# A change to a kernel

A Trainium2 kernel in raw Bass. Each change is traced through the code before it is run; then its result is given, and at the end why.

## The inputs

From the reference program:

~~~python
kernel_name = 'mk_cond_resid_d4_seqx_r4_b1aca9'
~~~

The reference program's inputs, by name, type and shape:

~~~text
x: float32 [64, 64, 256]
cond_8: float32 [64, 8]
L0_cond_skill_gate: float32 [8, 256, 1024]
L0_cond_skill_up: float32 [8, 256, 1024]
L0_cond_skill_down: float32 [8, 1024, 256]
L0_cond_shared_gate: float32 [256, 1024]
L0_cond_shared_up: float32 [256, 1024]
L0_cond_shared_down: float32 [1024, 256]
L1_cond_weight: float32 [8, 256, 256]
L1_cond_mask: float32 [256, 256]
L1_cond_bias: float32 [256]
L2_cond_W_base: float32 [256, 256]
L2_cond_b_base: float32 [256]
L2_cond_As: float32 [8, 16, 256]
L2_cond_Bs: float32 [8, 256, 16]
L3_cond_W_up: float32 [8, 512, 256]
L3_cond_b_up: float32 [8, 512]
L3_cond_W_gate: float32 [8, 512, 256]
L3_cond_b_gate: float32 [8, 512]
L3_cond_W_down: float32 [8, 256, 512]
L3_cond_b_down: float32 [8, 256]
~~~

## The kernel

This version passes the check below. Parts that the changes do not touch are left out, as marked.

~~~python
from contextlib import ExitStack
import concourse.bass as bass
from concourse import mybir
F32 = mybir.dt.float32
F32R = mybir.dt.float32r
I32 = mybir.dt.int32
ALU = mybir.AluOpType
ACT = mybir.ActivationFunctionType
AX = mybir.AxisListType
P = 128
NB, S, D = 64, 64, 256
E = 8
DC = D // P
I0, I3 = 1024, 512
R, ALPHA = 16, 32.0
NSH = NB // 2
NR0 = (2 * NB + E) // 2
# ... lines 18 to 21 left out
NU = NSH // 2
TURNLESS = 2 * (EARLY - FIRST)
S0, S1 = EARLY, EARLY + NR0
# ... lines 25 to 31 stand in the diff
NRAW = 3
HALF0 = 3 * PIECE
EXP0 = 2 * HALF0
EXP3 = 3 * PIECE
L2AT = 0
# ... lines 37 to 44 stand in the diff
DMA_RING = 6144
def build(nc, x, xT, cond, condT, w0, w1, mask, b1, w2, b2, w3, b3, out):
    mixes = nc.dram_tensor("mixes", (WPIECES, P, NU * P), F32, kind="Internal").ap()
    x3 = nc.dram_tensor("x3", (NB, S, D), F32, kind="Internal").ap()
    with ExitStack() as ctx:
        def sb(name, shape, dt=F32):
            return ctx.enter_context(nc.sbuf_tensor(name, shape, dt))
        def sem(name):
            return ctx.enter_context(nc.semaphore(name))
        acc = sb("acc", [P, NB + 1, D])
        W = sb("W", [P, 2, 2 * EXP0], F32R)
        Wh, Wl = W[:, 0, :], W[:, 1, :]
        raw = sb("raw", [P, NRAW, PIECE])
        RS = sb("RS", [P, 4096], F32R)
        FS = sb("FS", [P, 2560])
        routing = sb("routing", [P, 1720])
        X1 = sb("X1", [P, 2 * D])
        yB = sb("yB", [P, 4 * NB], F32R)[:, :]
        ident = sb("ident", [P, P])
        one = sb("one", [P, 1])
        weight0 = sb("weight0", [P, NR0])
# ... lines 66 to 74 stand in the diff
        end3 = sb("end3", [1, E], I32)
        XSET = [RS[:, at:at + 1024] for at in (0, 3072)]
        xh = [[xs[:, 512 * p:512 * p + 256] for p in range(2)] for xs in XSET]
# ... lines 78 to 91 left out
        rsplit = [t[:, SPARE + 768:SPARE + 1024] for t in (Wh, Wl)]
        x2h, x2l = (Wl[:, MAT + 2 * D * k:MAT + 2 * D * (k + 1)] for k in range(2))
        kept, x3out = (raw[:, 2, 2 * D * k:2 * D * (k + 1)] for k in range(2))
# ... lines 95 to 108 stand in the diff
        passed = rt[:, 1100:1100 + 7 * NR0]
        ended = rt[:, 1600:1600 + NR0]
        x1, z = routing[:, 0:2 * D], routing[:, 2 * D:4 * D]
# ... lines 112 to 118 stand in the diff
        mix_ps = bank[4:6]
        pair_ps = bank[6]
        pair_out_ps = [pair_ps[:, D * p:D * (p + 1)] for p in range(2)]
# ... lines 122 to 124 left out
        up3_ps, gate3_ps, out3_ps = bank[0:2], bank[2:4], bank[6:8]
        turn3_ps, turnh_ps = bank[4], bank[5]
        first_in = [sem(f"first_in{i}") for i in range(6)]
# ... lines 128 to 134 stand in the diff
        mixed_in = [sem(f"mixed_in{k}") for k in range(2)]
        mixed_out = [sem(f"mixed_out{k}") for k in range(2)]
        spilled = [sem(f"spilled{k}") for k in range(NSTAGE)]
# ... lines 138 to 141 left out
        route_read = sem("route_read")
        tables_ready = sem("tables_ready")
# ... lines 144 to 146 left out
        primed, up_pre, gate_pre, out_pre = sem("primed"), sem("up_pre"), sem("gate_pre"), sem("out_pre")
# ... lines 148 to 155 left out
        cross_done, join_step, x1_done, t1_done = sem("cross_done"), sem("join_step"), sem("x1_done"), sem("t1_done")
        x1t_done, l1_done = sem("x1t_done"), sem("l1_done")
        z_done, kept_done, t2_done = sem("z_done"), sem("kept_done"), sem("t2_done")
        x2h_done, x2l_done, base_done = sem("x2h_done"), sem("x2l_done"), sem("base_done")
        ranks_done, turnr_done = sem("ranks_done"), sem("turnr_done")
# ... lines 161 to 166 stand in the diff
        silu_done, hid3_done, turnh_done = sem("silu_done"), sem("hid3_done"), sem("turnh_done")
        h3h_done, h3l_done = sem("h3h_done"), sem("h3l_done")
# ... lines 169 to 174 stand in the diff
        @block.sync
        def _(sp):
            def load_x(g, p, slot=None):
                for j in range(2):
# ... lines 179 to 182 left out
                    dst = xraw[p].rearrange("p (c j s) -> p c j s", c=DC, j=2)[:, :, j, :]
                    sp.dma_start(dst, xT[bass.ds(b, 1)].rearrange("a p c s -> p (a c) s")).then_inc(xraw_in[p], 16)
            def home_x(pair):
                for j in range(2):
                    src = x.rearrange("(t j) s d -> t j s d", j=2)[bass.ds(2 * pair, 2), j]
                    sp.dma_start(acc[S * j:S * (j + 1), bass.ds(2 * pair, 2), :],
                                 src.rearrange("t s d -> s t d")).then_inc(x_in_acc, 16)
            def first_piece(i):
                sp.dma_start(first_raw[i], w0[0, :, i * PIECE:(i + 1) * PIECE]).then_inc(first_in[i], 16)
            def spill(n):
                for k in range(2):
                    sp.wait_ge(mixed_out[k], 2 * n + 2)
                sp.dma_start(mixes[n], staged[n % NSTAGE]).then_inc(spilled[n % NSTAGE], 16)
            def load_mix(u, buffer, after=None):
                if after is not None:
                    sp.wait_ge(l1_done, after)
                src = mixes.rearrange("q p (u n) -> u p q n", u=NU)[bass.ds(u, 1)].rearrange("a p q n -> p (a q) n")
                sp.dma_start(mats[buffer].rearrange("p (q n) -> p q n", q=WPIECES), src).then_inc(mix_in[buffer], 16)
            sp.dma_start(condt, cond).then_inc(cond_in, 16)
# ... lines 202 to 253 left out
            def load_late(t):
                for k in range(2):
                    sp.wait_ge(xl_done, S1 + 2 * t + k - 1)
                    load_x(EARLY + 2 * t + k, k)
            def store_x3(n, u):
                sp.wait_ge(x3_done, 2 * n + 2)
# ... lines 260 to 264 left out
            sp.wait_ge(down_done, 2 * S1)
# ... lines 266 to 273 left out
            with sp.Fori(2, UL - 1) as k:
                load_late(k + 1)
                store_x3(2 * k - 2, UE - 2 + k)
# ... lines 277 to 326 stand in the diff
        def _(pool):
            def iota(dst, pattern, base, per_partition):
                return pool.iota(dst, pattern=pattern, base=base, channel_multiplier=per_partition,
# ... lines 330 to 337 left out
            pool.memset(ident[:, :], 0.0).then_inc(consts_made, 1)
            pool.wait_ge(consts_made, 1)
            pool.affine_select(out=tri, in_=tri, compare_op=ALU.is_gt, fill=0.0, base=0,
                               pattern=[[1, NB]], channel_multiplier=-1)
            pool.affine_select(out=ident[:, :], in_=ident[:, :], compare_op=ALU.not_equal, fill=1.0,
                               base=0, pattern=[[-1, P]], channel_multiplier=1).then_inc(consts_made, 1)
            def ones_like(n, parts=slice(0, P)):
                return one[parts, :].broadcast_to([parts.stop - parts.start, n])
            def load(k, src):
                pool.dma_start(raw[:, k, :], src).then_inc(raw_in[k], 16)
            def split(k, at, done, first):
                hi, lo = Wh[:, at:at + PIECE], Wl[:, at:at + PIECE]
                pool.tensor_tensor(hi, raw[:, k, :], ones_like(PIECE), ALU.mult).then_inc(done, 1)
                pool.wait_ge(done, first + 1)
                pool.tensor_tensor(lo, raw[:, k, :], hi.bitcast(F32), ALU.subtract).then_inc(done, 1)
# ... lines 353 to 366 left out
            for q in (1, 3):
                part = slice(32 * q, 32 * q + 32)
# ... lines 369 to 372 left out
            for n in range(WPIECES):
# ... lines 374 to 383 left out
                at = stacked[n % 4]
# ... lines 385 to 452 left out
            for turn in range(1, E):
# ... lines 454 to 456 left out
                if turn == 2:
                    pool.wait_ge(lora_done, NSH)
# ... lines 459 to 462 left out
        def _(pe):
            def route_counts_():
                pe.wait_ge(consts_made, 2)
# ... lines 466 to 469 left out
                pe.matmul(turn_ps[0][0:NB, 16:32], ones[:, 0:NB], both, start=True, stop=True).then_inc(route_counts, 1)
            def route_sums_():
                pe.wait_ge(route_slots, 1)
                pe.wait_ge(hl_done, 2 * FIRST - 1)
# ... lines 474 to 479 stand in the diff
                for i, (ah, al, bh, bl) in enumerate(pairs):
                    pe.matmul(ps, ah, bh, start=(i == 0), stop=False)
                    pe.matmul(ps, ah, bl, start=False, stop=False)
                    mm = pe.matmul(ps, al, bh, start=False, stop=(i == n - 1))
                return mm
            def chunk(t, c):
                return t[:, c * P:(c + 1) * P]
# ... lines 487 to 491 left out
            def up_gate(g, p, h, e, n2, first=False, xset=0):
                at = ((e + 1) % 2) * EXP0 + h * HALF0
# ... lines 494 to 499 left out
                for ps, k, done in ((gate_ps[h], 0, gate_done), (up_ps[h], 1, up_done)):
                    if first:
                        pe.wait_ge(first_ready, 2 * h + k + 1)
                    product(ps[:, :], [(chunk(xh[xset][p], c), chunk(xl[xset][p], c),
                                        *weights(at + k * PIECE + c * 512, 512))
                                       for c in range(DC)]).then_inc(done, 1)
            def turn(h, n2, first=False):
# ... lines 507 to 509 left out
                for c in range(4):
                    mm = pe.transpose(chunk(turn_ps[h], c), chunk(hid[h], c), ident[:, :])
                mm.then_inc(turn_done, 1)
            def down(g, p, h, e, n2, first=False):
                at = ((e + 1) % 2) * EXP0 + h * HALF0 + 2 * PIECE
# ... lines 515 to 521 left out
                ps = out_ps[p][:, 0:D]
                if not isinstance(e, int):
                    both = out_ps[p].rearrange("p (k n) -> p k n", k=2)
                    for c in range(4):
# ... lines 526 to 528 left out
                        mm = pe.matmul(both, chunk(hh[h], c), w2_, start=(h == 0 and c == 0), stop=(h == 1 and c == 3))
# ... lines 530 to 533 left out
                for c in range(4):
# ... lines 535 to 537 left out
                    mm = pe.matmul(ps, chunk(hl[h], c), wh, start=False, stop=(h == 1 and c == 3))
# ... lines 539 to 717 left out
            last = load_expert(S1 - 1)
# ... lines 719 to 770 left out
            prime(out3_ps[0][:, 0:D]).then_inc(primed, 1)
# ... lines 772 to 776 left out
            def turn_x3(i, q, first=False):
                pe.wait_ge(gathered_in[q], 32 // NGATHER * (i - q) + 32)
                if first:
                    pe.wait_ge(z_done, NU)
                else:
                    pe.wait_ge(x3l_done, i)
# ... lines 783 to 793 stand in the diff
                    for c in range(DC):
                        wh, wl = weights(at + k * PIECE + c * 512, 512)
                        for x, w in ((x3h, wh), (x3h, wl), (x3l, wh)):
                            mm = pe.matmul(ps[:, :], chunk(x, c), w, start=False, stop=(c == 1 and x is x3l),
                                           skip_group_check=True)
                    mm.then_inc(done, 1)
            def turn_h(i, first=False):
                pe.wait_ge(hid3_done, i + 1)
                if not first:
                    pe.wait_ge(h3l_done, i)
# ... lines 804 to 852 stand in the diff
            act.activation(small[:, 32:40], condt, ACT.Exp, bias=small[:, 17:18],
                           accum_out=small[:, 18:19]).then_inc(route_exp, 1)
            act.activation(small[:, 283:284], condt[:, 0:1], ACT.Gelu_apprx_tanh)
            def split_x(g, p, free=None, xset=1):
# ... lines 857 to 859 left out
                act.activation(xh[xset][p], xraw[p], ACT.Copy).then_inc(xh_done, 1)
# ... lines 861 to 865 left out
            def hidden_hi(h, n2, first=False, skipped=0):
# ... lines 867 to 869 left out
                act.activation(hh[h], turn_ps[h][:, :], ACT.Copy).then_inc(hh_done, 1)
            def hidden_hi_shared(h, n2):
                act.wait_ge(hid_done, n2 + 1)
                act.wait_ge(down_done, n2 - 1)
                act.activation(hh[h], hid[h], ACT.Copy).then_inc(hh_done, 1)
            def stack(n):
# ... lines 876 to 879 left out
                act.activation(stacked[n % 4][here, :], raw[here, k, :], ACT.Copy).then_inc(stack_hi, 1)
            def mix_out(s):
                n, half = s // 2, s % 2
# ... lines 883 to 885 left out
                dst = staged[n % NSTAGE].rearrange("p (b q r) -> p q b r", q=8, r=4)[:, 4 * half:4 * half + 2]
# ... lines 887 to 950 left out
            def hi(arrived, count, dst, src, done, free=None, freed=None):
                act.wait_ge(arrived, count)
                if free is not None:
                    act.wait_ge(free, freed)
                act.activation(dst, src, ACT.Copy).then_inc(done, 1)
# ... lines 956 to 963 left out
            def cross_over(n, u, first=False):
# ... lines 965 to 968 left out
                for j in range(2):
                    src = acc[halves[1 - j], bass.ds(NSH + 2 * u, 2), :].rearrange("p a d -> p (a d)")
# ... lines 971 to 1025 left out
                unit(2 * two, 0)
                unit(2 * two + 1, 1)
            unit(UL - 2, 0)
# ... lines 1029 to 1091 stand in the diff
            def done(op):
                count[0] += 1
                op.then_inc(route_step, 1)
                dve.wait_ge(route_step, count[0])
            TT, TS, STT = dve.tensor_tensor, dve.tensor_scalar, dve.scalar_tensor_tensor
# ... lines 1097 to 1102 left out
            ex, junk = small[:, 32:40], small[:, 40:48]
# ... lines 1104 to 1112 left out
            def route_choose():
                dve.wait_ge(cond_in, 16)
                done(dve.tensor_reduce(m1, condt, AX.X, ALU.max))
                TS(nm1, m1, -1.0, None, ALU.mult).then_inc(route_max, 1)
                dve.wait_ge(consts_made, 2)
# ... lines 1118 to 1125 left out
            def route_weights():
# ... lines 1127 to 1134 left out
                for w in (w1c, w2c):
                    done(TT(w, w, rc, ALU.mult))
                    done(TS(col(28), w, TOP_SCALE, None, ALU.mult))
                    done(STT(w, w, 1.0 - TOP_SCALE, col(28), ALU.mult, ALU.add))
# ... lines 1139 to 1144 stand in the diff
                    done(TT(b[:, :, k:E], a[:, :, k:E], a[:, :, 0:E - k], ALU.add))
            def route_read_counts():
                dve.wait_ge(route_counts, 1)
                dve.tensor_copy(counts, turn_ps[0][0:NB, 0:32]).then_inc(route_read, 1)
                dve.wait_ge(route_read, 1)
            largest3, top3, index3, shift3, turns3 = small[:, 232:240], *(small[:, k:k + 1] for k in (240, 241, 242, 243))
            def rotate3(values, period):
                done(TT(junk, largest3, values, ALU.mult))
                done(dve.tensor_reduce(shift3, junk, AX.X, ALU.add))
                done(TS(values, values, shift3, None, ALU.subtract))
                done(TS(junk, values, 0.0, None, ALU.is_lt))
# ... lines 1156 to 1172 stand in the diff
                TS(T1, iota_slot, pos1, None, ALU.is_equal)
                TS(T3, iota_slot[:, 0:SLOTS3], pos3, None, ALU.is_equal)
                done(TS(T2, iota_slot, pos2, None, ALU.is_equal))
                done(TS(TW, T1, w1c, None, ALU.mult))
                done(STT(TW, T2, w2c, TW, ALU.mult, ALU.add))
                TT(T1, T1, T2, ALU.add).then_inc(route_slots, 1)
            def route_turns():
                done(TS(present, groups, 0.0, None, ALU.is_gt))
                running_sums(present, turns)
                done(dve.tensor_copy(turns3, turns[:, 1, E - 1:E]))
                done(TT(turns, turns, present, ALU.subtract))
                rotate3(turns[:, 1, :], turns3)
# ... lines 1185 to 1205 stand in the diff
                done(TT(v, iota_slot[:, 0:n].unsqueeze(2).broadcast_to([NB, n, k]),
                        ends[:, a, 0:k].unsqueeze(1).broadcast_to([NB, n, k]), ALU.is_ge))
                done(TT(v, v, present[:, a, 0:k].unsqueeze(1).broadcast_to([NB, n, k]), ALU.mult))
            def route_group_turns(a, turn_of):
# ... lines 1210 to 1243 stand in the diff
                elif (pair, q) == (0, 2):
                    route_group_turns(0, turn0)
                elif (pair, q) == (1, 2):
# ... lines 1247 to 1255 left out
            def split_x(g, p, xset=1):
                dve.wait_ge(xh_done, g + 1)
                TT(xl[xset][p], xraw[p], xh[xset][p].bitcast(F32), ALU.subtract).then_inc(xl_done, 1)
            def hidden(h, n2, turned=None):
# ... lines 1260 to 1265 left out
                TT(hid[h], up_ps[h][:, :], gl[h], ALU.mult).then_inc(hid_done, 1)
            def hidden_lo(h, n2):
                dve.wait_ge(hh_done, n2 + 1)
                TT(hl[h], turn_ps[h][:, :], hh[h].bitcast(F32), ALU.subtract).then_inc(hl_done, 1)
# ... lines 1270 to 1272 left out
            def add_shared(g, p, pairs=False):
                dve.wait_ge(down_done, 2 * (g - p) + 4 if pairs else 2 * g + 2)
                dve.wait_ge(x_in_acc, 16 * (g - p) + 32)
                at = acc[:, bass.ds(g, 1), :].rearrange("p a d -> p (a d)")
# ... lines 1277 to 1280 left out
            def mix_out(s):
                n, half = s // 2, s % 2
# ... lines 1283 to 1285 left out
                dst = staged[n % NSTAGE].rearrange("p (b q r) -> p q b r", q=8, r=4)[:, 4 * half + 2:4 * half + 4]
# ... lines 1287 to 1504 left out
            def hidden3(i, p, first=False):
                dve.wait_ge(silu_done, i + 1)
                dve.wait_ge(gate3_done, i + 1)
                if not first:
                    dve.wait_ge(turnh_done, i)
                TT(hid3, gate3_ps[p][:, :], act3, ALU.mult).then_inc(hid3_done, 1)
            def finish3(i, q, first=False):
                dve.wait_ge(down3_done, i + 2)
# ... lines 1513 to 1542 stand in the diff
           L3_cond_W_gate, L3_cond_b_gate, L3_cond_W_down, L3_cond_b_down):
    import numpy as np
# ... lines 1545 to 1566 left out
    w3 = np.concatenate([rows(np.swapaxes(np.asarray(w), 1, 2)).reshape(E, P, PIECE)
                         for w in (L3_cond_W_up, L3_cond_W_gate, L3_cond_W_down)], axis=2)
    b3 = np.concatenate([np.asarray(b) for b in (L3_cond_b_up, L3_cond_b_gate, L3_cond_b_down)], axis=1)
    ins = {
# ... lines 1571 to 1576 left out
        "w3": w3, "b3": b3,
    }
    ins = {k: np.ascontiguousarray(v) for k, v in ins.items()}
# ... lines 1580 to 1586 stand in the diff
~~~

## The check

Each version is built for the chip and then run in the instruction-level simulator with its race detector on. The run must end, and the outputs must be finite and agree with the reference within bounds. A version can fail by a data race, a semaphore race, a deadlock, NaN or inf, wrong values, a read of memory that it has not written, or a refusal by the build. The simulator fills memory that was never written with NaN and refuses most reads of bytes that still belong to an earlier tile.

## Change 1, to the kernel above

~~~diff
--- before.py
+++ after.py
@@ -25,7 +25,9 @@
 WPIECES = 16
 WFIRST = 6
 NSTAGE = 4
-G3 = (NB + E) // 2
+G3 = NB // 2
+NMIXED3 = E // 2
+FULL3 = G3 - NMIXED3
 SLOTS0, SLOTS3 = 2 * NR0, 2 * G3
 SLOTS = SLOTS0 + SLOTS3
 PIECE = 1024
@@ -37,8 +39,10 @@
 MAT = PIECE
 SPARE = MAT + 4 * PIECE
 NBIAS = 2 * I3 + D
+E_GAP, BIAS_GAP = 5, 7
 BSLOTS = NBIAS // D
-NGATHER = 8
+NGATHER = G3 // NMIXED3
+MIXED = NGATHER - 1
 NONE = NB
 TOP_SCALE = 1.0 / 12
 WARM_UP = 12
@@ -66,9 +70,10 @@
         Y1 = sb("Y1", [P, NSH, E])
         place = sb("place", [1, SLOTS], I32)
         source = sb("source", [1, SLOTS], I32)
-        dest3 = sb("dest3", [1, SLOTS3], I32)
         turn0 = sb("turn0", [1, NR0], I32)
-        turn3 = sb("turn3", [1, G3], I32)
+        turn3 = sb("turn3", [1, FULL3], I32)
+        chosen_mixed = sb("chosen_mixed", [1, E], I32)
+        bias_at = sb("bias_at", [1, SLOTS3], I32)
         chosen0 = sb("chosen0", [1, E], I32)
         chosen3 = sb("chosen3", [1, E], I32)
         end0 = sb("end0", [1, E], I32)
@@ -95,14 +100,17 @@
         kept_both = kept.rearrange("p (k d) -> p k d", k=2)
         x3h, x3l = RS[:, 0:256], RS[:, 256:512]
         h3h, h3l = RS[:, 512:1024], RS[:, 1024:1536]
-        gathered = [acc[:, BSLOTS * E + k, :] for k in range(NGATHER)]
+        gathered = [acc[:, k, :] for k in (25, 26, 27, 47, 28, 29, 30, 31)]
+        mixed_w = [acc[:, 48 + 4 * k:52 + 4 * k, :].rearrange("p a d -> p (a d)") for k in range(4)]
+        mixed_w += [FS[:, 0:PIECE], raw[:, 2, :]]
+        h3f, x3f = routing[:, 0:2 * D], routing[:, 2 * D:3 * D]
         act3, hid3 = FS[:, 1024:1536], FS[:, 1536:2048]
         result = [FS[:, 2048:2304], FS[:, 2304:2560]]
         first_raw = [acc[:, NSH + 4 * i:NSH + 4 * (i + 1), :].rearrange("p a d -> p (a d)") for i in range(6)]
         rt = routing[0:NB, :]
         iota_slot = rt[:, 0:SLOTS0]
         T1, T2, TW = (rt[:, 136 * k:136 * k + 136] for k in range(1, 4))
-        T3 = rt[:, 544:616]
+        T3 = rt[:, 544:544 + SLOTS3]
         small = rt[:, 616:900]
         tri, ones = rt[:, 900:964], rt[:, 964:1092]
         condt = rt[:, 1092:1100]
@@ -112,7 +120,6 @@
         b12, b2s = routing[:, 4 * D:5 * D], routing[:, 5 * D:6 * D]
         b1c = routing[:, 6 * D:6 * D + DC]
         ranks = [b2s[:, P * k:P * (k + 1)] for k in range(2)]
-        slot_row = routing[0:1, 1400:1400 + SLOTS3]
         tab = [routing[0:1, 2 * NR0 + SLOTS * k:2 * NR0 + SLOTS * (k + 1)] for k in range(5)]
         bank = [ctx.enter_context(nc.psum_tensor(f"bank{k}", [P, 512], F32)) for k in range(8)]
         gate_ps, up_ps, turn_ps, out_ps = bank[0:2], bank[2:4], bank[4:6], bank[6:8]
@@ -128,7 +135,7 @@
         first_hi, first_ready = sem("first_hi"), sem("first_ready")
         x_in_acc = sem("x_in_acc")
         cond_in, cond_wide_in = sem("cond_in"), sem("cond_wide_in")
-        consts_made, bias3_in, bias3_last = sem("consts_made"), sem("bias3_in"), sem("bias3_last")
+        consts_made, bias3_in = sem("consts_made"), sem("bias3_in")
         cond_rows_in, y_step, y_ready = sem("cond_rows_in"), sem("y_step"), sem("y_ready")
         stack_hi, stack_lo = sem("stack_hi"), sem("stack_lo")
         masked, mix_in = sem("masked"), [sem(f"mix_in{k}") for k in range(2)]
@@ -161,6 +168,7 @@
         rh_done, rl_done, lora_done = sem("rh_done"), sem("rl_done"), sem("lora_done")
         x3_done, x3_stored = sem("x3_done"), sem("x3_stored")
         gathered_in = [sem(f"gathered_in{k}") for k in range(NGATHER)]
+        mixed_w_in = [sem(f"mixed_w_in{m}") for m in range(3)]
         t3_done = sem("t3_done")
         x3h_done, x3l_done = sem("x3h_done"), sem("x3l_done")
         up3_done, gate3_done = sem("up3_done"), sem("gate3_done")
@@ -169,6 +177,12 @@
         down3_done = sem("down3_done")
         y_done = sem("y_done")
         out_done = [sem(f"out_done{p}") for p in range(2)]
+        def bias_rows(e):
+            return BSLOTS * e + BIAS_GAP * (e >= E_GAP)
+        def step_at(r, q):
+            return r + q // NGATHER, q % NGATHER
+        def first_slot(r, q):
+            return 2 * FULL3 + 2 * r if q == MIXED else 2 * ((NGATHER - 1) * r + q)
         def half_rows(n):
             return slice(S * (n % 2), S * (n % 2) + S)
         block = ctx.enter_context(nc.Block())
@@ -277,50 +291,64 @@
                 load_mix(k + 1, 1, after=4 * k)
                 store_x3(2 * k - 1, k)
                 load_mix(UE + k, 0, after=4 * k + 2)
-            def load_bias3(turns, arrived):
-                for t in turns:
-                    e = sp.value_load(chosen3[0:1, t:t + 1], min_val=0, max_val=E - 1)
-                    sp.dma_start(acc[:, BSLOTS * t:BSLOTS * (t + 1), :].rearrange("p a d -> p (a d)"),
-                                 b3[bass.ds(e, 1)].broadcast_to([P, NBIAS])).then_inc(arrived, 16)
+            def load_bias3():
+                for e in range(E):
+                    sp.dma_start(acc[:, bias_rows(e):bias_rows(e) + BSLOTS, :].rearrange("p a d -> p (a d)"),
+                                 b3[e:e + 1].broadcast_to([P, NBIAS])).then_inc(bias3_in, 16)
             store_x3(2 * UL - 4, UE + UL - 3)
             load_mix(NU - 1, 1, after=4 * UL - 4)
             sp.wait_ge(x1_done, NU - 2)
-            load_bias3((0, 1, 2, 3, 4, 7), bias3_in)
-            sp.wait_ge(x1_done, NU - 1)
-            load_bias3((5,), bias3_in)
+            load_bias3()
             store_x3(2 * UL - 3, UL - 1)
             store_x3(2 * UL - 2, UE + UL - 2)
-            def gather(i, q, after=None):
-                batches = [sp.value_load(source[0:1, bass.ds(SLOTS0 + 2 * i + j, 1)], min_val=0, max_val=NB - 1)
+            def gather(r, q, after=None):
+                batches = [sp.value_load(source[0:1, bass.ds(SLOTS0 + first_slot(r, q) + j, 1)], min_val=0, max_val=NB - 1)
                            for j in range(2)]
                 if after is not None:
                     sp.wait_ge(x3_stored, 16 * after)
                 for j, b in enumerate(batches):
                     sp.dma_start(gathered[q][S * j:S * (j + 1), :], x3[bass.ds(b, 1)].rearrange("a s d -> (a s) d"))\
                         .then_inc(gathered_in[q], 16)
-            def put(i, p):
-                batches = [sp.value_load(dest3[0:1, bass.ds(2 * i + j, 1)], min_val=0, max_val=NB + SLOTS3 - 1)
+            def put(r, q):
+                i, p = NGATHER * r + q, q % 2
+                batches = [sp.value_load(source[0:1, bass.ds(SLOTS0 + first_slot(r, q) + j, 1)], min_val=0, max_val=NB - 1)
                            for j in range(2)]
                 sp.wait_ge(y_done, i + 1)
                 for j, b in enumerate(batches):
                     sp.dma_start(out[bass.ds(b, 1)].rearrange("a s d -> (a s) d"),
                                  result[p][S * j:S * (j + 1), :]).then_inc(out_done[p], 16)
+            def load_mixed(r, pieces, up_gate_free=None, down_free=None):
+                if up_gate_free is not None:
+                    sp.wait_ge(gate3_done, up_gate_free)
+                if down_free is not None:
+                    sp.wait_ge(down3_done, down_free)
+                for k in pieces:
+                    m, j = k // 2, k % 2
+                    e = sp.value_load(chosen_mixed[0:1, bass.ds(2 * r + j, 1)], min_val=0, max_val=E - 1)
+                    src = w3[bass.ds(e, 1), :, m * PIECE:(m + 1) * PIECE].rearrange("a p n -> p (a n)")
+                    sp.dma_start(mixed_w[k], src).then_inc(mixed_w_in[m], 16)
             gather(0, 0, after=NU - 1)
-            gather(1, 1)
+            gather(0, 1)
             store_x3(2 * UL - 1, UE + UL - 1)
-            gather(2, 2, after=NU)
-            for i in range(3, NGATHER):
-                gather(i, i)
+            gather(0, 2, after=NU)
+            for q in range(3, NGATHER):
+                gather(0, q)
             sp.wait_ge(x1_done, NU)
-            load_bias3((6,), bias3_last)
-            with sp.Fori(0, (G3 - NGATHER) // NGATHER) as ring:
+            load_mixed(0, (0, 1, 2))
+            with sp.Fori(0, NMIXED3 - 1) as r:
                 for q in range(NGATHER):
-                    put(NGATHER * ring + q, q % 2)
-                    gather(NGATHER * ring + q + NGATHER, q)
-            for i in range((G3 - NGATHER) // NGATHER * NGATHER, G3):
-                put(i, i % 2)
-                if i + NGATHER < G3:
-                    gather(i + NGATHER, i % NGATHER)
+                    put(r, q)
+                    gather(r + 1, q)
+                    if q < 3:
+                        load_mixed(r, (3 + q,))
+                    elif q == MIXED - 1:
+                        load_mixed(r + 1, (0,), up_gate_free=NGATHER * r + MIXED + 1)
+                    elif q == MIXED:
+                        load_mixed(r + 1, (1, 2), down_free=NGATHER * r + MIXED + 2)
+            for q in range(NGATHER):
+                put(NMIXED3 - 1, q)
+                if q < 3:
+                    load_mixed(NMIXED3 - 1, (3 + q,))
             for k in range(2):
                 sp.wait_ge(out_done[k], 32 * (G3 // 2))
         @block.gpsimd
@@ -474,6 +502,8 @@
                 colb = small[:, 8:9]
                 pe.matmul(turn_ps[0][0:1, 0:SLOTS0], colb, T1, start=True, stop=True)
                 pe.matmul(turn_ps[0][0:1, SLOTS0:SLOTS], colb, T3, start=True, stop=True)
+                pe.matmul(turn_ps[0][0:1, SLOTS + SLOTS0:SLOTS + SLOTS0 + SLOTS3], small[:, 19:20], T3,
+                          start=True, stop=True)
                 pe.matmul(turn_ps[0][:, SLOTS:SLOTS + SLOTS0], ones, TW, start=True, stop=True).then_inc(route_sums, 1)
             def product(ps, pairs):
                 n = len(pairs)
@@ -783,11 +813,29 @@
                 for c in range(DC):
                     mm = pe.transpose(chunk(turn3_ps, c), chunk(gathered[q], c), ident[:, :])
                 mm.then_inc(t3_done, 1)
-            def load_expert3(i):
-                return pe.value_load(turn3[0:1, bass.ds(i, 1)], min_val=0, max_val=E - 1)
-            def up_gate3(i, p, e):
+            def load_expert3(r, q):
+                if q == MIXED:
+                    return None
+                return pe.value_load(turn3[0:1, bass.ds(first_slot(r, q) // 2 if isinstance(r, int)
+                                                        else (NGATHER - 1) * r + q, 1)], min_val=0, max_val=E - 1)
+            def mixed_product(ps, stationary, at, n, c, last):
+                for j in range(2):
+                    half = slice(S * j, S * (j + 1))
+                    mm = pe.matmul(ps[half, 0:n], chunk(stationary, c)[:, half], mixed_w[2 * at + j][:, c * n:(c + 1) * n],
+                                   start=False, stop=last, skip_group_check=True)
+                return mm
+            def up_gate3(r, q, e):
+                i, p = NGATHER * r + q, q % 2
+                pe.wait_ge(x3l_done, i + 1)
+                if e is None:
+                    for ps, k, pre, done in ((up3_ps[p], 0, up_pre, up3_done), (gate3_ps[p], 1, gate_pre, gate3_done)):
+                        pe.wait_ge(mixed_w_in[k], 32 * r + 32)
+                        pe.wait_ge(pre, i + 1)
+                        for c in range(DC):
+                            mm = mixed_product(ps, x3f, k, 512, c, c == DC - 1)
+                        mm.then_inc(done, 1)
+                    return
                 at = ((e + 2) % 4) * EXP3
-                pe.wait_ge(x3l_done, i + 1)
                 pe.wait_ge(split3, 6 * e + 4)
                 for ps, k, pre, done in ((up3_ps[p], 0, up_pre, up3_done), (gate3_ps[p], 1, gate_pre, gate3_done)):
                     pe.wait_ge(pre, i + 1)
@@ -804,49 +852,57 @@
                 for c in range(4):
                     mm = pe.transpose(chunk(turnh_ps, c), chunk(hid3, c), ident[:, :])
                 mm.then_inc(turnh_done, 1)
-            def down3(i, p, e):
+            def down3(r, q, e):
+                i = NGATHER * r + q
+                ps = out3_ps[q % 2][:, 0:D]
+                pe.wait_ge(h3l_done, i + 1)
+                if e is None:
+                    pe.wait_ge(mixed_w_in[2], 32 * r + 32)
+                    pe.wait_ge(out_pre, i + 1)
+                    for c in range(4):
+                        mm = mixed_product(ps, h3f, 2, D, c, c == 3)
+                    mm.then_inc(down3_done, 1)
+                    return
                 at = ((e + 2) % 4) * EXP3 + 2 * PIECE
-                pe.wait_ge(h3l_done, i + 1)
                 pe.wait_ge(split3, 6 * e + 6)
                 pe.wait_ge(out_pre, i + 1)
-                ps = out3_ps[p][:, 0:D]
                 for c in range(4):
                     wh, wl = weights(at + c * D, D)
                     for h, w in ((h3h, wh), (h3h, wl), (h3l, wh)):
                         mm = pe.matmul(ps, chunk(h, c), w, start=False, stop=(c == 3 and h is h3l),
                                        skip_group_check=True)
                 mm.then_inc(down3_done, 1)
-            def step3(i, q, before=True, after=True, after2=True, first=False, e_before=None):
-                p = q % 2
+            def step3(r, q, before=True, after=True, after2=True, first=False, e_before=None):
+                i = NGATHER * r + q
                 if before:
-                    down3(i - 1, 1 - p, e_before)
+                    down3(*step_at(r - 1, q - 1 + NGATHER), e_before)
                 if after:
-                    e_after = load_expert3(i + 1)
+                    e_after = load_expert3(*step_at(r, q + 1))
                 turn_h(i, first=first)
                 if after:
-                    up_gate3(i + 1, 1 - p, e_after)
-                e_before = load_expert3(i)
+                    up_gate3(*step_at(r, q + 1), e_after)
+                e_before = load_expert3(r, q)
                 if after2:
                     turn_x3(i + 2, (q + 2) % NGATHER)
                 return e_before
             turn_x3(0, 0, first=True)
             lora(NU - 1)
-            up_gate3(0, 0, load_expert3(0))
+            up_gate3(0, 0, load_expert3(0, 0))
             pe.wait_ge(x3_done, 2 * NU)
             prime(out3_ps[1][:, 0:D]).then_inc(primed, 1)
             turn_x3(1, 1)
             e = step3(0, 0, before=False, first=True)
-            for i in range(1, 4):
-                e = step3(i, i, e_before=e)
-            down3(3, 1, e)
-            with pe.Fori(0, G3 // NGATHER - 1) as ring:
+            for q in range(1, 4):
+                e = step3(0, q, e_before=e)
+            down3(0, 3, e)
+            with pe.Fori(0, NMIXED3 - 1) as ring:
                 for k in range(NGATHER):
-                    i, q = NGATHER * ring + 4 + k, (4 + k) % NGATHER
-                    e = step3(i, q, before=k > 0, e_before=e)
-                down3(NGATHER * ring + 3 + NGATHER, 1, e)
-            for i in range(G3 - NGATHER, G3):
-                e = step3(i, i % NGATHER, before=i > G3 - NGATHER, after=i < G3 - 1, after2=i < G3 - 2, e_before=e)
-            down3(G3 - 1, 1, e)
+                    r, q = step_at(ring, 4 + k)
+                    e = step3(r, q, before=k > 0, e_before=e)
+                down3(ring + 1, 3, e)
+            for q in range(4, NGATHER):
+                e = step3(NMIXED3 - 1, q, before=q > 4, after=q < NGATHER - 1, after2=q < NGATHER - 2, e_before=e)
+            down3(NMIXED3 - 1, MIXED, e)
         @block.scalar
         def _(act):
             act.wait_ge(route_max, 1)
@@ -1029,63 +1085,85 @@
             unit(UL - 1, 1, last=True)
             x1_out(NU - 1)
             ranks_hi(NU - 2)
-            def bias_turn(i):
-                return act.value_load(turn3[0:1, bass.ds(i, 1)], min_val=0, max_val=E - 1)
-            def bias_in_psum(e, ps, part, slots, done):
-                rows_ = acc[:, bass.ds(BSLOTS * e + part, slots), :].rearrange("p a d -> p (a d)")
-                act.activation(ps[:, 0:slots * D], rows_, ACT.Copy).then_inc(done, 1)
-            def up_bias(i, p, e, first=False):
+            def bias_starts(r, q):
+                slot = first_slot(r, q)
+                return [act.value_load(bias_at[0:1, bass.ds(slot + j, 1)], min_val=0, max_val=bias_rows(E - 1))
+                        for j in range(2 if q == MIXED else 1)]
+            def bias_in_psum(starts, ps, part, slots, done):
+                for j, at in enumerate(starts):
+                    rows_ = slice(0, P) if len(starts) == 1 else halves[j]
+                    op = act.activation(ps[rows_, 0:slots * D],
+                                        acc[rows_, bass.ds(at + part, slots), :].rearrange("p a d -> p (a d)"), ACT.Copy)
+                op.then_inc(done, 1)
+            def up_bias(i, p, starts, first=False):
                 if not first:
                     act.wait_ge(silu_done, i - 1)
-                bias_in_psum(e, up3_ps[p], 0, 2, up_pre)
-            def gate_bias(i, p, e, first=False):
+                bias_in_psum(starts, up3_ps[p], 0, 2, up_pre)
+            def gate_bias(i, p, starts, first=False):
                 if not first:
                     act.wait_ge(hid3_done, i - 1)
-                bias_in_psum(e, gate3_ps[p], 2, 2, gate_pre)
-            def out_bias(i, p, first=False):
-                e = bias_turn(i)
+                bias_in_psum(starts, gate3_ps[p], 2, 2, gate_pre)
+            def out_bias(r, q, first=False):
+                starts = bias_starts(r, q)
                 if not first:
-                    act.wait_ge(y_done, i - 1)
-                bias_in_psum(e, out3_ps[p], 4, 1, out_pre)
+                    act.wait_ge(y_done, NGATHER * r + q - 1)
+                bias_in_psum(starts, out3_ps[q % 2], 4, 1, out_pre)
             def silu(i, p, first=False):
                 act.wait_ge(up3_done, i + 1)
                 if not first:
                     act.wait_ge(hid3_done, i)
                 act.activation(act3, up3_ps[p][:, :], ACT.Silu).then_inc(silu_done, 1)
-            def step3(i, p, before=True, after=True, after2=True, first=False, second=False):
+            def hidden3_hi(r, q, second=False):
+                i = NGATHER * r + q
+                act.wait_ge(turnh_done, i + 1)
+                if not second:
+                    act.wait_ge(down3_done, i + 1)
+                if q == MIXED:
+                    act.activation(h3f[:, 0:D], turnh_ps[:, 0:D], ACT.Copy).then_inc(h3h_done, 1)
+                else:
+                    act.activation(h3h, turnh_ps[:, :], ACT.Copy).then_inc(h3h_done, 1)
+            def x3_hi(r, q, first=False):
+                i = NGATHER * r + q
+                act.wait_ge(t3_done, i + 1)
+                if not first:
+                    act.wait_ge(gate3_done, i)
+                if q == MIXED:
+                    act.activation(x3f[:, 0:P], turn3_ps[:, 0:P], ACT.Copy).then_inc(x3h_done, 1)
+                else:
+                    act.activation(x3h, turn3_ps[:, 0:D], ACT.Copy).then_inc(x3h_done, 1)
+            def step3(r, q, before=True, after=True, after2=True, first=False, second=False):
+                i, p = NGATHER * r + q, q % 2
                 if before:
-                    hi(turnh_done, i, h3h, turnh_ps[:, :], h3h_done,
-                       *((None, None) if second else (down3_done, i)))
+                    hidden3_hi(*step_at(r - 1, q - 1 + NGATHER), second=second)
                 silu(i, p, first=first)
                 if after2:
-                    e = bias_turn(i + 2)
-                    up_bias(i + 2, p, e)
+                    starts = bias_starts(*step_at(r, q + 2))
+                    up_bias(i + 2, p, starts)
                 if after:
-                    hi(t3_done, i + 2, x3h, turn3_ps[:, 0:D], x3h_done, gate3_done, i + 1)
+                    x3_hi(*step_at(r, q + 1))
                 if after2:
-                    gate_bias(i + 2, p, e)
-                out_bias(i, p, first=first or second)
+                    gate_bias(i + 2, p, starts)
+                out_bias(r, q, first=first or second)
             act.wait_ge(primed, 1)
-            act.wait_ge(bias3_in, 16 * (E - 1))
-            for i in range(2):
-                e = bias_turn(i)
-                up_bias(i, i, e, first=True)
-                gate_bias(i, i, e, first=True)
+            act.wait_ge(bias3_in, 16 * E)
+            for q in range(2):
+                starts = bias_starts(0, q)
+                up_bias(q, q, starts, first=True)
+                gate_bias(q, q, starts, first=True)
             x2_hi(NU - 1)
             ranks_hi(NU - 1)
-            hi(t3_done, 1, x3h, turn3_ps[:, 0:D], x3h_done)
+            x3_hi(0, 0, first=True)
             step3(0, 0, before=False, first=True)
             act.wait_ge(primed, 2)
-            step3(1, 1, second=True)
-            step3(2, 0)
-            step3(3, 1)
-            act.wait_ge(bias3_last, 16)
-            with act.Fori(2, G3 // 2 - 1) as pair:
-                step3(2 * pair, 0)
-                step3(2 * pair + 1, 1)
-            step3(G3 - 2, 0, after2=False)
-            step3(G3 - 1, 1, after=False, after2=False)
-            hi(turnh_done, G3, h3h, turnh_ps[:, :], h3h_done, down3_done, G3)
+            step3(0, 1, second=True)
+            step3(0, 2)
+            step3(0, 3)
+            with act.Fori(0, NMIXED3 - 1) as ring:
+                for k in range(NGATHER):
+                    step3(*step_at(ring, 4 + k))
+            for q in range(4, NGATHER):
+                step3(NMIXED3 - 1, q, after=q < NGATHER - 1, after2=q < NGATHER - 2)
+            hidden3_hi(NMIXED3 - 1, MIXED)
         @block.vector
         def _(dve):
             count = [0]
@@ -1139,6 +1217,8 @@
             groups, sum1, sum2, ends, begins, places = (blocks(k) for k in (104, 120, 136, 152, 168, 184))
             present, turns = blocks(248), blocks(264)
             counts = small[:, 200:232]
+            odd, left = (passed[:, k:k + 2 * E].rearrange("b (a e) -> b a e", a=2) for k in (0, 2 * E))
+            full_slots = passed[:, 4 * E:4 * E + 1]
             def running_sums(first, last):
                 for a, b, k in ((first, sum1, 1), (sum1, sum2, 2), (sum2, last, 4)):
                     dve.tensor_copy(b[:, :, 0:k], a[:, :, 0:k])
@@ -1156,17 +1236,28 @@
                 done(STT(values, junk, period, values, ALU.mult, ALU.add))
             def route_places():
                 ints = small[:, 88:104].bitcast(I32)
-                done(TS(ints, counts[:, 16:32], 1.0, None, ALU.add))
+                TS(ints[:, 0:E], counts[:, 16:24], 1.0, None, ALU.add)
+                done(TS(ints[:, E:2 * E], counts[:, 24:32], 0.0, None, ALU.add))
                 done(TS(ints, ints, 1, None, ALU.logical_shift_right))
                 done(dve.tensor_copy(groups, ints.rearrange("b (a e) -> b a e", a=2)))
                 running_sums(groups, ends)
                 done(TT(begins, ends, groups, ALU.subtract))
+                done(STT(odd, groups, -2.0, counts[:, 16:32].rearrange("b (a e) -> b a e", a=2), ALU.mult, ALU.add))
+                running_sums(odd, left)
+                done(TT(left, left, odd, ALU.subtract))
+                done(TS(full_slots, ends[:, 1, E - 1:E], 2.0, None, ALU.mult))
+                done(TS(left[:, 1, :], left[:, 1, :], full_slots, None, ALU.add))
                 totals3 = counts[:, 24:32]
                 done(dve.tensor_reduce(top3, totals3, AX.X, ALU.max))
                 first_of(totals3, top3, index3, largest3)
                 rotate3(begins[:, 1, :], ends[:, 1, E - 1:E])
                 done(TT(ends[:, 1, :], begins[:, 1, :], groups[:, 1, :], ALU.add))
                 done(STT(places, begins, 2.0, counts[:, 0:16].rearrange("b (a e) -> b a e", a=2), ALU.mult, ALU.add))
+                place3, left3 = places[:, 1, :], left[:, 1, :]
+                done(TT(left3, left3, place3, ALU.subtract))
+                done(STT(junk, groups[:, 1, :], 2.0, counts[:, 8:16], ALU.mult, ALU.is_le))
+                done(TT(left3, left3, junk, ALU.mult))
+                done(TT(place3, place3, left3, ALU.add))
                 for m, a, pos in ((M1, 0, pos1), (M2, 0, pos2), (M1, 1, pos3)):
                     done(TT(junk, places[:, a, :], m, ALU.mult))
                     done(dve.tensor_reduce(pos, junk, AX.X, ALU.add))
@@ -1185,21 +1276,27 @@
                 picks, terms = (passed[:, k:k + E * E].rearrange("b (t e) -> b t e", t=E) for k in (0, E * E))
                 def by_turn(t):
                     return t.unsqueeze(1).broadcast_to([NB, E, E])
-                for a, n in ((0, NR0), (1, G3)):
+                ends3 = largest3
+                done(TS(junk, ends[:, 1, :], float(FULL3), None, ALU.min))
+                done(TS(ends3, junk, 0.0, None, ALU.add))
+                for r in range(1, NMIXED3):
+                    done(STT(ends3, junk, float((NGATHER - 1) * r + 1), ends3, ALU.is_ge, ALU.add))
+                for a in range(2):
                     done(TT(picks, by_turn(turns[:, a, :]), iota_slot[:, 0:E].unsqueeze(2).broadcast_to([NB, E, E]),
                             ALU.is_equal))
                     done(TT(picks, picks, by_turn(present[:, a, :]), ALU.mult))
                     done(TT(terms, picks, by_turn(eid), ALU.mult))
                     done(dve.tensor_reduce(begins[:, a, :], terms, AX.X, ALU.add))
-                    done(TS(junk, ends[:, a, :], float(-n), None, ALU.add))
-                    done(TT(terms, picks, by_turn(junk), ALU.mult))
+                    if a == 0:
+                        done(TS(junk, ends[:, 0, :], float(-NR0), None, ALU.add))
+                    done(TT(terms, picks, by_turn(ends3 if a else junk), ALU.mult))
                     done(dve.tensor_reduce(places[:, a, :], terms, AX.X, ALU.add))
                 TS(chosen0[:, :], begins[0:1, 0, :], float(E + 1), float(E), ALU.add, ALU.min)
                 TS(chosen3[:, :], begins[0:1, 1, :], float(E), float(E - 1), ALU.add, ALU.min)
                 TS(end0[:, :], places[0:1, 0, :], float(NR0 + EARLY), 2.0, ALU.add, ALU.mult)
-                done(TS(end3[:, :], places[0:1, 1, :], float(G3 + 1), None, ALU.add))
+                done(TS(end3[:, :], places[0:1, 1, :], 1.0, None, ALU.add))
             def passed_groups(a):
-                n, k = ((NR0, E - 1), (G3, E))[a]
+                n, k = ((NR0, E - 1), (FULL3, E))[a]
                 return passed[:, 0:n * k].rearrange("b (n k) -> b n k", n=n), n, k
             def route_passed(a):
                 v, n, k = passed_groups(a)
@@ -1210,34 +1307,34 @@
                 v, n, _ = passed_groups(a)
                 done(dve.tensor_reduce(ended[:, 0:n], v, AX.X, ALU.add))
                 done(TS(turn_of[:, :], ended[0:1, 0:n], float(E - 1), None, ALU.min))
+            high = routing[0:1, 1400:1400 + SLOTS3]
             batch, flag, part = (tab[k] for k in range(3))
-            whole, odd = (tab[k].bitcast(I32) for k in (3, 4))
+            whole, odd_ = (tab[k].bitcast(I32) for k in (3, 4))
             def route_read_sums():
                 dve.wait_ge(route_sums, 1)
                 for j in range(2):
                     half = slice(S * j, S * (j + 1))
                     dve.tensor_copy(weight0[half, :], turn_ps[0][half, SLOTS + j:SLOTS + SLOTS0:2])
+                TS(bias_at[:, :], turn_ps[0][0:1, SLOTS + SLOTS0:SLOTS + SLOTS0 + SLOTS3], float(E), None, ALU.add)
                 TS(batch, turn_ps[0][0:1, 0:SLOTS], float(NONE), None, ALU.add).then_inc(route_read, 1)
             def route_sources():
-                done(dve.tensor_copy(slot_row, iota_slot[0:1, 0:SLOTS3]))
+                done(TS(high, bias_at[:, :], float(E_GAP), float(BIAS_GAP), ALU.is_ge, ALU.mult))
+                done(TS(chosen_mixed[:, :], bias_at[:, 2 * FULL3:SLOTS3], 0.0, None, ALU.add))
+                STT(bias_at[:, :], bias_at[:, :], float(BSLOTS), high, ALU.mult, ALU.add)
                 dve.wait_ge(route_read, 2)
                 TS(source[:, :], batch, float(NB - 1), None, ALU.min)
                 done(dve.tensor_copy(whole, batch))
             def route_parts():
-                done(TS(odd, whole, 1, None, ALU.bitwise_and))
+                done(TS(odd_, whole, 1, None, ALU.bitwise_and))
                 done(TS(whole, whole, 1, None, ALU.logical_shift_right))
                 for j in range(2):
-                    op = TS(flag[:, j::2], odd[:, j::2], float(j), float(NSH), ALU.not_equal, ALU.mult)
+                    op = TS(flag[:, j::2], odd_[:, j::2], float(j), float(NSH), ALU.not_equal, ALU.mult)
                 done(op)
                 done(TT(part, whole, flag, ALU.add))
             def route_dests():
                 done(TS(flag, batch, float(NONE), float(NB), ALU.is_ge, ALU.mult))
                 done(TT(part, part, flag, ALU.add))
-                TS(place[:, :], part, float(NONE), None, ALU.min)
-                b3_, f3 = batch[:, SLOTS0:SLOTS], flag[:, SLOTS0:SLOTS]
-                done(TS(f3, f3, 1.0 / NB, None, ALU.mult))
-                done(TT(f3, f3, slot_row[:, :], ALU.mult))
-                TT(dest3[:, :], b3_, f3, ALU.add).then_inc(tables_ready, 1)
+                TS(place[:, :], part, float(NONE), None, ALU.min).then_inc(tables_ready, 1)
             def routing_in_pair(pair, q):
                 if (pair, q) == (0, 1):
                     route_passed(0)
@@ -1513,30 +1610,40 @@
                 if not first:
                     dve.wait_ge(out_done[q % 2], 16 * (i - q % 2))
                 TT(result[q % 2], out3_ps[q % 2][:, 0:D], gathered[q], ALU.add).then_inc(y_done, 1)
-            def lo(i, dst, src, hi, hi_done, done_):
-                dve.wait_ge(hi_done, i)
-                TT(dst, src, hi.bitcast(F32), ALU.subtract).then_inc(done_, 1)
-            def step3(i, q, before=True, after=True, first=False, early=False):
+            def x3_lo(r, q):
+                dve.wait_ge(x3h_done, NGATHER * r + q + 1)
+                if q == MIXED:
+                    dve.tensor_copy(x3f[:, P:D], turn3_ps[:, P:D]).then_inc(x3l_done, 1)
+                else:
+                    TT(x3l, turn3_ps[:, 0:D], x3h.bitcast(F32), ALU.subtract).then_inc(x3l_done, 1)
+            def hidden3_lo(r, q):
+                dve.wait_ge(h3h_done, NGATHER * r + q + 1)
+                if q == MIXED:
+                    dve.tensor_copy(h3f[:, D:2 * D], turnh_ps[:, D:2 * D]).then_inc(h3l_done, 1)
+                else:
+                    TT(h3l, turnh_ps[:, :], h3h.bitcast(F32), ALU.subtract).then_inc(h3l_done, 1)
+            def step3(r, q, before=True, after=True, first=False, early=False):
+                i = NGATHER * r + q
                 if before:
-                    lo(i, h3l, turnh_ps[:, :], h3h, h3h_done, h3l_done)
+                    hidden3_lo(*step_at(r - 1, q - 1 + NGATHER))
                 hidden3(i, q % 2, first=first)
                 if after:
-                    lo(i + 2, x3l, turn3_ps[:, 0:D], x3h, x3h_done, x3l_done)
+                    x3_lo(*step_at(r, q + 1))
                 if before:
                     finish3(i - 1, (q - 1) % NGATHER, first=early)
-            lo(1, x3l, turn3_ps[:, 0:D], x3h, x3h_done, x3l_done)
+            x3_lo(0, 0)
             finish(NU - 1)
             step3(0, 0, before=False, first=True)
-            step3(1, 1, early=True)
-            step3(2, 2, early=True)
-            step3(3, 3)
-            with dve.Fori(0, G3 // NGATHER - 1) as ring:
+            step3(0, 1, early=True)
+            step3(0, 2, early=True)
+            step3(0, 3)
+            with dve.Fori(0, NMIXED3 - 1) as ring:
                 for k in range(NGATHER):
-                    step3(NGATHER * ring + 4 + k, (4 + k) % NGATHER)
-            for i in range(G3 - NGATHER, G3):
-                step3(i, i % NGATHER, after=i < G3 - 1)
-            lo(G3, h3l, turnh_ps[:, :], h3h, h3h_done, h3l_done)
-            finish3(G3 - 1, (G3 - 1) % NGATHER)
+                    step3(*step_at(ring, 4 + k))
+            for q in range(4, NGATHER):
+                step3(NMIXED3 - 1, q, after=q < NGATHER - 1)
+            hidden3_lo(NMIXED3 - 1, MIXED)
+            finish3(G3 - 1, MIXED)
 def kernel(x, cond_8, L0_cond_skill_gate, L0_cond_skill_up, L0_cond_skill_down, L0_cond_shared_gate,
            L0_cond_shared_up, L0_cond_shared_down, L1_cond_weight, L1_cond_mask, L1_cond_bias,
            L2_cond_W_base, L2_cond_b_base, L2_cond_As, L2_cond_Bs, L3_cond_W_up, L3_cond_b_up,
@@ -1580,7 +1687,7 @@
     nc = bacc.Bacc("TRN2", target_bir_lowering=False, num_devices=1, dynamic_dma_scratch_size=DMA_RING)
     aps = {k: nc.dram_tensor(f"in_{k}", v.shape, mybir.dt.from_np(v.dtype), kind="ExternalInput").ap()
            for k, v in ins.items()}
-    out = nc.dram_tensor("out_rows", (NB + SLOTS3, S, D), F32, kind="ExternalOutput").ap()
+    out = nc.dram_tensor("out_rows", (NB, S, D), F32, kind="ExternalOutput").ap()
     build(nc, **aps, out=out)
     result = run_bass_kernel_spmd(nc, [{f"in_{k}": v for k, v in ins.items()}], core_ids=[0])
-    return result.results[0]["out_rows"][:NB]
+    return result.results[0]["out_rows"]
~~~

### Trace

1. Hunks in order.
 - Constants: `G3` 36→32, `NMIXED3`=4, `FULL3`=28, `NGATHER`=8, `MIXED`=7, `SLOTS3`=64, `SLOTS`=200.
 - Tiles: `dest3` removed; `chosen_mixed`, `bias_at` added; `turn3` is 28 wide.
 - Aliases: `gathered`, `mixed_w`, `h3f`, `x3f`, `T3`.
 - Semaphores: `bias3_last` removed, three `mixed_w_in` added.
 - Sync queue: bias loads, gather, put, `load_mixed`.
 - PE: an extra routing matmul, `mixed_product`, a new ring.
 - ACT: bias by slot, `hidden3_hi`, `x3_hi`.
 - DVE: routing tables, `x3_lo`, `hidden3_lo`.
 - Output: 64 rows.

2. Do the `acc` aliases overlap? `BSLOTS`=5. `bias_rows` puts experts 0..4 on rows 0..24 and 5..7 on 32..46. `gathered` takes 25, 26, 27, 47, 28..31. `mixed_w[0..3]` takes 48..63. These are disjoint within 65 rows.

3. Are the early bias loads safe after `x1_done` 14? The store calls give `NU`=16 units with UL=UE=8: n=13 is u=7, n=14 is u=14, n=15 is u=15. `cross_over` reads row 32+2u, and the low rows are 2u. Units 14 and 15 own 28..31 and 60..63. Unit 7 owns 14, 15, 46, 47 and belongs to the first fourteen. Rows 0..24 and 32..46 are therefore free. Gathers into 28..31 come after `x3_stored` 256, and rows 48..59 are loaded after `x1_done` 16.

4. Could the first gathers read batches that unit 15 has not stored? `gather(0, 0, after=NU - 1)` and `gather(0, 1)` read slots 0..3. `rotate3` puts the largest expert first; it has at least 8 batches, so at least 4 full groups. Its first four batches in rank order have indices of at most 59. Unit 15 holds 60..63, so those reads hit stored data.

5. Are the places a permutation of 64 slots? For layer 3, `groups` is floor(n/2). An even number of experts, at most 8, is odd, so full groups number 28..32. A batch of rank below 2·groups goes to 2·begin+rank. Otherwise `left3` is twice all groups plus the exclusive sum of odd ones. With counts summing to 64, every slot is filled once. Surplus full groups 28..31 fall in slots 56..63 and go through the mixed path, whose two experts may be equal. Neither `source` nor `bias_at` has an empty layer-3 slot.

6. Scratch: `odd`, `left`, `full_slots` occupy `passed` columns 0..32, clear of `condt`. `largest3` is reused as `ends3` only after `rotate3(turns[:, 1, :], turns3)`. `junk` is recomputed for a=0 after `ends3` is finished. `done` separates each dependent pair.

7. Is `end3` right in steps? Group j runs at step j + j//7, so an exclusive end m becomes m + (m-1)//7. The code adds one for each `junk` ≥ 8, 15, 22. Example m=8: 8+1=9; group 7 is step 8 and ends at 9. `down3_done` is i+2 after step i, as `finish3` waits, so `end3`=10 matches step 8. An absent turn gives 1, and its buffer has no user.

8. The new routing matmul writes columns 336..400 of partition 0 in `turn_ps[0]`; TW uses 200..336. The bank has 512 columns, and `first_mm` clears bits rather than data, as the Trainium skill's PSUM page states. Its stationary `small[:, 19:20]` is unchanged code; its writer is left out. `+ float(E)` fits an index stored as e-E, the same convention as `chosen3`.

9. Does `route_sources` read `bias_at` too early? `TS(high...)` precedes `dve.wait_ge(route_read, 2)`, while `bias_at` was written in `route_read_sums` before the op that carries that increment. The Trainium skill says a same-engine read-after-write needs a semaphore or an intervening op. `TS(batch...)` stands between the two, but a race detector may want the wait. If a `hidden` runs between the two functions, and before the second a `hidden_lo` waits on the `hh_done` that follows its `hid_done`, that orders them. The calls are left out, so this remains a possible race. `chosen_mixed` reads `bias_at` under `done` before the in-place STT, and `tables_ready` comes later.

10. Mixed weights, r=0: pieces 0, 1, 2 go after `x1_done` 16; 3, 4, 5 after puts 0, 1, 2. PE needs `mixed_w_in[0]`, `[1]` ≥ 32 at step 7, and each has two loads of 16. Middle, r=1: piece 0 of r=2 waits `gate3_done` 16, which is step 15's gate. Pieces 1, 2 wait `down3_done` 17, which is step 15's down. Pieces 3, 4, 5 of r=2 follow `y_done` 17, 18, 19, after that down. Last, r=3: the tail loads 3, 4, 5. The sync queue waits for gate 8r+8 after `put(r, 6)`; that gate needs `gather(r, 7)` and piece 3, both issued earlier. No cycle forms.

11. `mixed_w[4]` is FS 0..1024, clear of `act3` at 1024. `mixed_w[5]` is `raw[:, 2, :]`, where `kept` and `x3out` lay; it is loaded after put(0,2), when all x3 stores are complete. Whether the pool's expert loads use raw slot 2 in layer 3 is left out; `kept` living there during the first turns suggests slots 0 and 1.

12. `mixed_product`: fp32 on both sides, stationary [128,64], output at partitions 0 or 64, N=512 or 256, inside one bank. `start=False` adds onto the ACT-written bias with the bits set by `prime`. Both halves' bias activations precede the increment on the same FIFO engine.

13. `x3_hi` and `x3_lo` for q=7: ACT writes columns 0..128 of `x3f`, then DVE, after `x3h_done` i+1, writes 128..256. PE waits `x3l_done` i+1. `h3f` splits at 256 alike. These lie on `x1` and `z`, dead by step 6. ACT and DVE read each bank in sequence, so they do not collide.

14. Step counts. PE: steps 0..3, ring 0..2 covering 4..27, tail 28..31. ACT and DVE match. `down3(ring + 1, 3, e)` closes step 8·ring+11, and the next body opens with `before=False`. `step_at(r - 1, q + 7)` gives i-1 for q=0 (mixed of r-1) and q=3. `turn3` tops at 27. `turn_x3` wants 4·8r+32, two loads per ring.

15. Output: `out_done` for odd i is 16(i-1), and the final count is 32·16 per parity. Each batch is written once, so 64 rows suffice.

16. Weighing: no printed line shows a certain fault. The riskiest new access is the reuse of `mixed_w` across rings, closed by `gate3_done` 8r+8 and `down3_done` 8r+9. What remains is the `bias_at` read ahead of its wait, then the unseen users of raw slot 2. The forecast is a pass.

Verdict before the run: it passes the check (chance of passing: 74 in 100).

### Result

The version passed the check.

## Why change 1 passed

A near version failed with a data race:

~~~text
RaceCondition: Single-core race (core 0)
WRITE(routing) without proper synchronization with prior op WRITE(routing) which is DVE instruction #150, but this WRITE is only synchronized with DVE instructions through #147.
Prior Instruction I-12131 : DVE TensorScalarPtr out=[dt.float32@routing_set+136:[[1720, 1], [1, 64]]] in=[dt.float32@bank4_set+336:[[512, 1], [1, 64]], 8] op0=AluOpType.add reverse0=False op1=AluOpType.bypass reverse1=False apply_transpose=False is_tensor_scalar_addr=False is_scalar_tensor_tensor=False is_tensor_tensor_scan=False negate_second_output=False 
[cut]
~~~

From that version to this one:

~~~diff
--- before.py
+++ after.py
@@ -1308,5 +1308,5 @@
                 done(dve.tensor_reduce(ended[:, 0:n], v, AX.X, ALU.add))
                 done(TS(turn_of[:, :], ended[0:1, 0:n], float(E - 1), None, ALU.min))
-            expert_of, high = (routing[0:1, at:at + SLOTS3] for at in (136, 200))
+            high = routing[0:1, 1400:1400 + SLOTS3]
             batch, flag, part = (tab[k] for k in range(3))
             whole, odd_ = (tab[k].bitcast(I32) for k in (3, 4))
@@ -1316,10 +1316,10 @@
                     half = slice(S * j, S * (j + 1))
                     dve.tensor_copy(weight0[half, :], turn_ps[0][half, SLOTS + j:SLOTS + SLOTS0:2])
-                TS(expert_of, turn_ps[0][0:1, SLOTS + SLOTS0:SLOTS + SLOTS0 + SLOTS3], float(E), None, ALU.add)
+                TS(bias_at[:, :], turn_ps[0][0:1, SLOTS + SLOTS0:SLOTS + SLOTS0 + SLOTS3], float(E), None, ALU.add)
                 TS(batch, turn_ps[0][0:1, 0:SLOTS], float(NONE), None, ALU.add).then_inc(route_read, 1)
             def route_sources():
-                done(TS(high, expert_of, float(E_GAP), float(BIAS_GAP), ALU.is_ge, ALU.mult))
-                TS(chosen_mixed[:, :], expert_of[:, 2 * FULL3:SLOTS3], 0.0, None, ALU.add)
-                STT(bias_at[:, :], expert_of, float(BSLOTS), high, ALU.mult, ALU.add)
+                done(TS(high, bias_at[:, :], float(E_GAP), float(BIAS_GAP), ALU.is_ge, ALU.mult))
+                done(TS(chosen_mixed[:, :], bias_at[:, 2 * FULL3:SLOTS3], 0.0, None, ALU.add))
+                STT(bias_at[:, :], bias_at[:, :], float(BSLOTS), high, ALU.mult, ALU.add)
                 dve.wait_ge(route_read, 2)
                 TS(source[:, :], batch, float(NB - 1), None, ALU.min)
~~~

The easiest place to break is the expert index read out of `turn_ps[0]`. `route_read_sums` writes it just before `TS(batch, ...)`, with no wait between. `batch` is `tab[0]`, which starts at `2 * NR0` = 136 and spans `routing` columns 136 to 336.

The near version kept the index in `expert_of`, columns 136 to 200, inside `batch`. The message names that write: `routing_set+136`, 64 elements, from `bank4_set+336`, DVE #150. A later WRITE to `routing` was synchronized only through #147. The second op is cut off; it is likely `TS(batch, ...)`. By the code, that write would also replace the index before `route_sources` uses it.

Here the index goes to `bias_at`, its own tile from `sb("bias_at", [1, SLOTS3], I32)`, and `high` sits at 1400 to 1464, past the five tables, which end at 1136. Since `bias_at` is then scaled in place, `done(TS(chosen_mixed[:, :], ...))` finishes the read before the STT.

The deciding rule is in the message: for the checker, two writes of the same bytes on one DVE queue need a wait or an explicit drain between them. The Trainium skill's VectorE page supports the neighbouring case, that a same-engine read-after-write is not made safe by the queue.

On a chip. No chip run of this version is shown, and a pass in the simulator leaves that open.

The trace in hindsight. The forecast was right. Step 9 came nearest to the deciding place: it traced `bias_at` from its write to its first read and noted that `done` covers the `chosen_mixed` read. It did not check `bias_at` or `high` against the `tab` ranges, which is what the near version got wrong; step 6 covered other scratch only. 

The doubt in step 9, that `TS(high...)` reads `bias_at` ahead of `route_read` 2, is settled for the checker; what orders it is likely in the calls left out. Step 11's doubt over raw slot 2 is settled the same way, having rested on a guess. Step 3 inferred UL=UE=8 from the printed store calls; the lines that define them are left out.

To carry over. When a change adds a scratch slice to a hand-packed tile, compute its column range and compare it with every alias written nearby, including writes on the same VectorE queue with no wait between.
